# A change to a kernel

A Trainium2 kernel in Tile for eight cores. Each change is traced through the code before it is run; then its result is given, and at the end why.

## The reference

~~~python
import numpy as np
import jax
import jax.numpy as jnp
def _softmax(x, axis=-1):
    return jax.nn.softmax(x, axis=axis)
def _gelu(x):
    return jax.nn.gelu(x, approximate=True)
def _silu(x):
    return jax.nn.silu(x)
def _sigmoid(x):
    return jax.nn.sigmoid(x)
def _layernorm(x, axis=-1, eps=1e-05):
    m = jnp.mean(x, axis=axis, keepdims=True)
    v = jnp.var(x, axis=axis, keepdims=True)
    return (x - m) / jnp.sqrt(v + eps)
def _scatter_add(tgt, idx, src, axis=0):
    return tgt.at[idx].add(src)
def _segment_sum(src, seg, n):
    return jax.ops.segment_sum(src, seg, n)
kernel_name = 'mk_flamingo_gated_d1_seqx_r2_df3764'
def setup_float32(seed: int=0):
    np.random.seed(seed)
    _w = jnp.asarray
    def _rec_inputs():
        import jax
        import jax.numpy as jnp
        _rk = jax.random.key(0)
        x = 7.22e-05 + 1 * jax.random.normal(jax.random.fold_in(_rk, 1), (16, 256, 512), jnp.float32)
        _lenS = 256 - jax.random.randint(jax.random.fold_in(_rk, 7), (16,), 0, max(1, 256 // 4) + 1, jnp.int32)
        _lenS2 = 256 - jax.random.randint(jax.random.fold_in(_rk, 8), (16,), 0, max(1, 256 // 4) + 1, jnp.int32)
        _ctx_1024P = jax.random.normal(jax.random.fold_in(_rk, 11), (16, 16, 512), jnp.float32)
        _ctx_1024c = jax.random.dirichlet(jax.random.fold_in(_rk, 511), 0.3 * jnp.ones((16,), jnp.float32), (16, 256))
        _ctx_1024t = jnp.einsum('bsk,bkd->bsd', _ctx_1024c, _ctx_1024P)
        _ctx_1024t = _ctx_1024t * jax.lax.rsqrt(jnp.mean(jnp.square(_ctx_1024t)) + 1e-12) * 0.953939
        ctx_1024 = 4.13588e-05 + 0.999923 * (_ctx_1024t + 0.3 * jax.random.normal(jax.random.fold_in(_rk, 611), (16, 256, 512), jnp.float32))
        _g = jax.random.normal(jax.random.fold_in(_rk, 9001), (2, 1), jnp.float32)
        _g = jnp.sign(_g) * jnp.maximum(jnp.abs(_g), 1.0) + (_g == 0) * 1.0
        g_xattn = _g[0]
        g_ffn = _g[1]
        return (x, ctx_1024, g_xattn, g_ffn)
    x, ctx_1024, g_xattn, g_ffn = _rec_inputs()
    def _L0_xattn_setup():
        import jax, jax.numpy as jnp
        import numpy as np
        EMBED_DIM = 512
        B, QL, KL = (4, 1024, 1024)
        key = jax.random.key(0)
        k1, k2, k3, k4 = jax.random.split(key, 4)
        hidden_states = jax.random.normal(k1, (B, QL, EMBED_DIM), dtype=jnp.float32)
        decoder_hidden_states = jax.random.normal(k2, (B, KL, EMBED_DIM), dtype=jnp.float32)
        Wq = jax.random.normal(k3, (EMBED_DIM, EMBED_DIM), dtype=jnp.float32) * (1.0 / np.sqrt(EMBED_DIM))
        Wkv = jax.random.normal(k4, (EMBED_DIM, 2 * EMBED_DIM), dtype=jnp.float32) * (1.0 / np.sqrt(EMBED_DIM))
        return {'hidden_states': hidden_states, 'decoder_hidden_states': decoder_hidden_states, 'Wq': Wq, 'Wkv': Wkv}
    _L0_xattn_all = _L0_xattn_setup()
    _L0_xattn_in = {k: v for k, v in _L0_xattn_all.items() if k in ('Wq', 'Wkv')}
    del _L0_xattn_all
    def _L0_ffn_setup():
        import jax, jax.numpy as jnp
        import numpy as np
        K = 2
        key = jax.random.key(0)
        ks = jax.random.split(key, 9)
        B, S, D, O, E = (4, 512, 512, 512, 8)
        sc = 0.02
        return {'x': jax.random.normal(ks[0], (B, S, D), dtype=jnp.float32), 'gate_w': jax.random.normal(ks[1], (D, E), dtype=jnp.float32) * sc, 'gate_b': jax.random.normal(ks[2], (E,), dtype=jnp.float32) * sc, 'w1': jax.random.normal(ks[3], (E, D, O), dtype=jnp.float32) * sc, 'b1': jax.random.normal(ks[4], (E, O), dtype=jnp.float32) * sc, 'w2': jax.random.normal(ks[5], (E, O, O), dtype=jnp.float32) * sc, 'b2': jax.random.normal(ks[6], (E, O), dtype=jnp.float32) * sc, 'w3': jax.random.normal(ks[7], (E, O, O), dtype=jnp.float32) * sc, 'b3': jax.random.normal(ks[8], (E, O), dtype=jnp.float32) * sc}
    _L0_ffn_all = _L0_ffn_setup()
    _L0_ffn_in = {k: v for k, v in _L0_ffn_all.items() if k in ('gate_w', 'gate_b', 'w1', 'b1', 'w2', 'b2', 'w3', 'b3')}
    del _L0_ffn_all
    return {'x': x, 'ctx_1024': ctx_1024, 'g_xattn': g_xattn, 'g_ffn': g_ffn, 'L0_xattn_Wq': _L0_xattn_in['Wq'], 'L0_xattn_Wkv': _L0_xattn_in['Wkv'], 'L0_ffn_gate_w': _L0_ffn_in['gate_w'], 'L0_ffn_gate_b': _L0_ffn_in['gate_b'], 'L0_ffn_w1': _L0_ffn_in['w1'], 'L0_ffn_b1': _L0_ffn_in['b1'], 'L0_ffn_w2': _L0_ffn_in['w2'], 'L0_ffn_b2': _L0_ffn_in['b2'], 'L0_ffn_w3': _L0_ffn_in['w3'], 'L0_ffn_b3': _L0_ffn_in['b3']}
def reference_float32(x, ctx_1024, g_xattn, g_ffn, L0_xattn_Wq, L0_xattn_Wkv, L0_ffn_gate_w, L0_ffn_gate_b, L0_ffn_w1, L0_ffn_b1, L0_ffn_w2, L0_ffn_b2, L0_ffn_w3, L0_ffn_b3):
    import jax
    import jax.numpy as jnp
    def _L0_xattn_ref(hidden_states, decoder_hidden_states, Wq, Wkv):
        import jax, jax.numpy as jnp
        import numpy as np
        EMBED_DIM = 512
        B, QL, KL = (4, 1024, 1024)
        d = Wq.shape[0]
        scale = 1.0 / np.sqrt(d)
        query = hidden_states @ Wq
        kv = decoder_hidden_states @ Wkv
        key, value = jnp.split(kv, 2, axis=-1)
        scores = jnp.einsum('bqd,bkd->bqk', query, key) * scale
        w = jax.nn.softmax(scores, axis=-1)
        return jnp.einsum('bqk,bkd->bqd', w, value)
    def _L0_ffn_ref(x, gate_w, gate_b, w1, b1, w2, b2, w3, b3):
        import jax, jax.numpy as jnp
        import numpy as np
        K = 2
        E = gate_w.shape[-1]
        logits = jnp.einsum('bsd,de->bse', x, gate_w) + gate_b
        probs = jax.nn.softmax(logits, axis=1)
        vals, idx = jax.lax.top_k(probs, K)
        h = jax.nn.relu(jnp.einsum('bsd,edo->ebso', x, w1) + b1[:, None, None, :])
        h = jax.nn.relu(jnp.einsum('ebso,eop->ebsp', h, w2) + b2[:, None, None, :])
        y = jax.nn.relu(jnp.einsum('ebso,eop->ebsp', h, w3) + b3[:, None, None, :])
        onehot = jax.nn.one_hot(idx, E, dtype=x.dtype)
        w_tok = jnp.einsum('bske,bsk->bse', onehot, vals)
        ind = onehot.max(axis=2)
        v = jnp.einsum('ebso,bse->eo', y, w_tok)
        out = jnp.einsum('bse,eo->bso', ind, v)
        return out
    x = x + jnp.tanh(g_xattn[0]) * _L0_xattn_ref(_layernorm(x, axis=-1), ctx_1024, L0_xattn_Wq, L0_xattn_Wkv)
    x = x + jnp.tanh(g_ffn[0]) * _L0_ffn_ref(_layernorm(x, axis=-1), L0_ffn_gate_w, L0_ffn_gate_b, L0_ffn_w1, L0_ffn_b1, L0_ffn_w2, L0_ffn_b2, L0_ffn_w3, L0_ffn_b3)
    return x
_drawn_inputs = setup_float32
def setup_float32(seed=0):
    import zlib
    import numpy as np
    out = dict(_drawn_inputs(seed))
    spreads = {}
    factors = {'L0_ffn_gate_b': 64.0, 'L0_ffn_w1': 3.963, 'L0_ffn_b1': 8.0, 'L0_ffn_b2': 3.525}
    for name, (base, spread) in spreads.items():
        noise = np.random.default_rng([zlib.crc32(name.encode()), seed]).standard_normal(out[name].shape)
        drawn = base * np.exp(spread * noise) if base else spread * noise
        out[name] = jnp.asarray(drawn.astype(out[name].dtype))
    for name, factor in factors.items():
        out[name] = (out[name] * factor).astype(out[name].dtype)
    return out
def setup_inputs():
    return {k: jnp.asarray(v).astype(jnp.bfloat16) for k, v in setup_float32(0).items()}
def reference(**inputs):
    out = reference_float32(**{k: v.astype(jnp.float32) for k, v in inputs.items()})
    return jax.tree.map(lambda v: v.astype(jnp.bfloat16), out)
~~~

## The kernel

This version passes the check below.

~~~python
from contextlib import ExitStack
from concourse import mybir
import concourse.bass as bass
from concourse.masks import make_identity
F32 = mybir.dt.float32
I32 = mybir.dt.int32
BF = mybir.dt.bfloat16
FH = mybir.dt.float16
AF = mybir.ActivationFunctionType
OP = mybir.AluOpType
AX = mybir.AxisListType
ET = mybir.EngineType
E = 8
SL = 56
BLK = 5 * SL
NCOL = 296
XC = 128
DC = 8 * SL
ALL = [list(range(8))]
def input_shard_spec():
    r = ("core_a", "core_b", "hbm")
    return {"x": (r, None, None), "ctx_1024": (r, None, None)}
def kernel(tc, ins, outs):
    nc = tc.nc
    out = outs[0][:].flatten_outer_dims()
    x = ins["x"][:].flatten_outer_dims()
    ctx = ins["ctx_1024"][:].flatten_outer_dims()
    scale = 512 ** -0.5
    with ExitStack() as st:
        cst = st.enter_context(tc.tile_pool(name="cst", bufs=1))
        sm = st.enter_context(tc.tile_pool(name="sm", bufs=4))
        ps = st.enter_context(tc.tile_pool(name="ps", bufs=1, space=bass.MemoryType.PSUM))
        def T(shape, dt, name):
            return cst.tile(shape, dt, name=name)
        def pmm(name="mm"):
            return ps.tile([128, 512], F32, tag="mm", name=name, bufs=5)
        def ptp(shape, dt):
            return ps.tile(shape, dt, tag="tp", name="tp", bufs=3)
        xs = T([128, 4, 512], BF, "xs")
        cs = T([128, 4, 512], BF, "cs")
        wq = T([128, 4, 512], BF, "wq")
        wkv = T([128, 4, 1024], BF, "wkv")
        gw = T([128, 4, 8], BF, "gw")
        g2 = T([128, 2], BF, "g2")
        brow = T([12, 128], BF, "brow")
        wkvd = ins["L0_xattn_Wkv"][:].rearrange("(c p) d -> p c d", p=128)
        def rows(t, b):
            return t[256 * b : 256 * b + 256, :].rearrange("(c p) d -> p c d", p=128)
        nc.sync.dma_start(out=xs[:, 0:2, :], in_=rows(x, 0))
        nc.scalar.dma_start(out=cs[:, 0:2, :], in_=rows(ctx, 0))
        nc.sync.dma_start(out=wkv[:, :, 0:256], in_=wkvd[:, :, 0:256])
        nc.sync.dma_start(out=wkv[:, :, 256:512], in_=wkvd[:, :, 256:512])
        nc.sync.dma_start(out=wq[:], in_=ins["L0_xattn_Wq"][:].rearrange("(c p) d -> p c d", p=128))
        for i, n in enumerate(("g_xattn", "g_ffn")):
            nc.scalar.dma_start(out=g2[:, i : i + 1], in_=ins[n][:].unsqueeze(0).to_broadcast([128, 1]))
        nc.sync.dma_start(out=xs[:, 2:4, :], in_=rows(x, 1))
        nc.sync.dma_start(out=wkv[:, :, 512:1024], in_=wkvd[:, :, 512:1024])
        nc.sync.dma_start(out=cs[:, 2:4, :], in_=rows(ctx, 1))
        nc.sync.dma_start(out=gw[:], in_=ins["L0_ffn_gate_w"][:].rearrange("(c p) e -> p c e", p=128))
        pid = nc.sync.partition_id()
        for i, n in enumerate(("L0_ffn_b1", "L0_ffn_b2", "L0_ffn_b3")):
            nc.sync.dma_start(out=brow[4 * i : 4 * i + 4, :], in_=ins[n][:][bass.ds(pid, 1), :].rearrange("e (c p) -> (e c) p", p=128))
        W = {}
        for l in (1, 2, 3):
            W[l] = T([128, 4, 512], BF, f"w{l}")
            nc.sync.dma_start(out=W[l][:], in_=ins[f"L0_ffn_w{l}"][:][bass.ds(pid, 1), :, :].rearrange("e (c p) d -> p (e c) d", p=128))
        st.enter_context(tc.manual_schedule(engines={ET.PE, ET.Activation, ET.DVE, ET.Pool}))
        idf = T([128, 128], F32, "idf")
        idb = T([128, 128], BF, "idb")
        idh = T([128, 128], FH, "idh")
        mhalf = T([128, 2], F32, "mhalf")
        nc.vector.memset(mhalf[:], -0.5)
        zero = T([128, 512], BF, "zero")
        nc.vector.memset(zero[:], 0.0)
        make_identity(nc, idf[:])
        nc.vector.tensor_copy(out=idb[:], in_=idf[:])
        nc.vector.tensor_copy(out=idh[:], in_=idf[:])
        warm = T([128, 2], F32, "warm")
        ones = T([128, 128], FH, "ones")
        half = T([128, 128], BF, "half")
        nc.vector.memset(ones[:], 1.0)
        nc.vector.memset(half[:], 0.5)
        upper = T([128, 128], BF, "upper")
        nc.gpsimd.affine_select(out=upper[:], in_=ones[:], pattern=[[1, 128]], compare_op=OP.is_gt, fill=0.0, base=0, channel_multiplier=-1)
        nc.gpsimd.affine_select(out=upper[:], in_=upper[:], pattern=[[1, 128]], compare_op=OP.not_equal, fill=-1024.0, base=0, channel_multiplier=-1)
        iota = T([128, SL], FH, "iota")
        nc.gpsimd.iota(iota[:], pattern=[[1, SL]], base=-1024, channel_multiplier=0, allow_small_or_imprecise_dtypes=True)
        tg = T([128, 2], F32, "tg")
        m8 = [T([128, 2, 8], F32, f"m8{b}") for b in range(2)]
        dense, send, recv, every = [], [], [], []
        for b in range(2):
            send.append(send[0] if b else [T([128, 8, 5, SL], BF, f"send{j}") for j in range(2)])
            recv.append([T([128, 8, 5, SL], BF, f"recv{b}{j}") for j in range(2)])
            every.append(T([128, 8, 2, 512], BF, f"every{b}"))
            dense.append([T([128, 5, DC], BF, f"dense{b}{j}") for j in range(2)])
        cnts = [T([128, 2, 8], I32, f"cnts{b}") for b in range(2)]
        rcnt = [T([128, 8, 2], I32, f"rcnt{b}") for b in range(2)]
        one8 = T([1, 8], F32, "one8")
        nc.vector.memset(one8[:], 1.0)
        indp = T([128, 4, 32], BF, "indp")
        vrep = T([128, 4, 4, 32], F32, "vrep")
        indT = T([128, 4, 128], BF, "indT")
        indall = T([128, 8, 4, 128], BF, "indall")
        vacc = T([128, 4, 5], F32, "vacc")
        wall = T([128, 8, 4], FH, "wall")
        wsend = T([128, 8, 4], FH, "wsend")
        over = T([1, 8], F32, "over")
        limit = T([1, 2, 8], F32, "limit")
        nc.vector.memset(vacc[:, :, 4:5], 0.0)
        nc.vector.memset(limit[:, :, 0:4], SL / 2)
        nc.vector.memset(limit[:, 0, 4:8], NCOL / 2)
        nc.vector.memset(limit[:, 1, 4:8], (NCOL + XC) / 2)
        vown = T([128, 4], F32, "vown")
        vall = [T([128, 8, 2], F32, f"vall{hf}") for hf in range(2)]
        wsum = T([128, 4], F32, "wsum")
        bias = T([128, 3, 4], F32, "bias")
        nb3 = T([128, 4], F32, "nb3")
        h = T([128, 4, 512], FH, "h")
        hT = T([128, 4, 512], FH, "hT")
        cT = T([128, 4, 512], BF, "cT")
        qT = T([128, 4, 512], FH, "qT")
        kT = T([128, 4, 512], FH, "kT")
        v = T([128, 4, 512], FH, "v")
        P = T([128, 4, 256], FH, "P")
        PT = T([128, 2, 2, 256], FH, "PT")
        dg = T([128, 4, 128], FH, "dg")
        x1b = T([128, 4, 512], BF, "x1b")
        h2 = T([128, 4, 512], FH, "h2")
        h2T = T([128, 4, 512], FH, "h2T")
        ind = T([128, 4, 8], BF, "ind")
        hs = [[[T([128, 4, NCOL], BF, f"h{l}{j}{b}") for j in range(2)] for b in range(l + 1)] for l in range(2)]
        wtok = T([128, 4, 8], FH, "wtok")
        cc = st.enter_context(tc.collective(
            replica_groups=ALL, sems=12, stream="all",
            shared_outs=[t[:] for t in (*recv[0], *recv[1], *every, *rcnt, indall, wall, *vall)]))
        def bcast(i, dst, src, **pat):
            inc = cc.remote_dma_broadcast_einops(dst, src, remote_sem=cc.sems[i], **pat)
            cc.wait_inc(cc.sems[i], inc, acquire=[dst])
        def mmgroup(out, pairs):
            for i, (l, r) in enumerate(pairs):
                nc.tensor.matmul(out, lhsT=l, rhs=r, start=(i == 0), stop=(i == len(pairs) - 1))
        def stats(srcs, between=None):
            st6 = sm.tile([128, 2, 6], F32, tag="st6", name="st6")
            mv = sm.tile([128, 2, 2], F32, tag="mv", name="mv")
            rs = sm.tile([128, 2], F32, tag="rs", name="rs")
            for j in range(2):
                nc.vector.bn_stats(out=st6[:, j, :], in_=srcs[j])
                if j == 0 and between:
                    between()
            for j in range(2):
                nc.vector.bn_aggr(out=mv[:, j, :], in_=st6[:, j, :])
            nc.vector.tensor_scalar(out=rs[:], in0=mv[:, :, 1], scalar1=1e-5, scalar2=None, op0=OP.add)
            nc.gpsimd.tensor_tensor(out=rs[:], in0=rs[:], in1=mhalf[:], op=OP.pow)
            return mv, rs
        def normalize(dst, src, mv, rs, j):
            nc.vector.tensor_scalar(out=dst, in0=src, scalar1=mv[:, j, 0:1], scalar2=rs[:, j : j + 1], op0=OP.subtract, op1=OP.mult)
        def transpose4(src, dst, c, ident, dt, copy):
            pt = ptp([128, 4, 128], dt)
            for k in range(4):
                nc.tensor.transpose(pt[:, k, :], src[:, c, 128 * k : 128 * k + 128], ident[:])
            copy(out=dst[:, :, 128 * c : 128 * c + 128], in_=pt[:])
        def trC(c):
            transpose4(cs, cT, c, idb, BF, nc.vector.tensor_copy if c == 1 else nc.scalar.copy)
        def trC_mm(c):
            pt = ptp([128, 4, 128], BF)
            for k in range(4):
                nc.tensor.transpose(pt[:, k, :], cs[:, c, 128 * k : 128 * k + 128], idb[:])
            return pt
        def stats1(b, between=None):
            return stats([xs[:, 2 * b + j, :] for j in range(2)], between)
        def norm1(b, mv, rs):
            for j in range(2):
                normalize(h[:, 2 * b + j, :], xs[:, 2 * b + j, :], mv, rs, j)
        def trH(c):
            transpose4(h, hT, c, idh, FH, nc.vector.tensor_copy)
        def proj_mm(w, src, b, o2, js=(0, 1), p=None):
            p = p or pmm()
            for j in js:
                o = 128 * (2 * o2 + j)
                mmgroup(p[:, 256 * j : 256 * j + 256], [(w[:, k, o : o + 128], src[:, k, 256 * b : 256 * b + 256]) for k in range(4)])
            return p
        def proj_out(p, dst, b, o2, copy, **kw):
            copy(out=dst[:, 2 * o2 : 2 * o2 + 2, 256 * b : 256 * b + 256], in_=p[:].rearrange("p (j t) -> p j t", j=2), **kw)
        def proj(w, src, dst, b, o2, copy, **kw):
            proj_out(proj_mm(w, src, b, o2), dst, b, o2, copy, **kw)
        def K(b, o2):
            proj(wkv, cT, kT, b, o2, nc.scalar.copy)
        def Q(b, o2, dve):
            if dve:
                proj(wq, hT, qT, b, o2, lambda out, in_: nc.vector.tensor_scalar_mul(out=out, in0=in_, scalar1=scale))
            else:
                proj(wq, hT, qT, b, o2, nc.scalar.mul, mul=scale)
        def Q1(b, p):
            t = slice(256 * b, 256 * b + 256)
            nc.scalar.mul(out=qT[:, 2, t], in_=p[:, 0:256], mul=scale)
            nc.vector.tensor_scalar_mul(out=qT[:, 3, t], in0=p[:, 256:512], scalar1=scale)
        def SC(b):
            ps = [pmm("sc") for _ in range(2)]
            for o2 in range(2):
                for j in range(2):
                    q = 2 * b + j
                    for o in (2 * o2, 2 * o2 + 1):
                        nc.tensor.matmul(ps[j][:, 0:256], lhsT=qT[:, o, 128 * q : 128 * q + 128], rhs=kT[:, o, 256 * b : 256 * b + 256], start=(o == 0), stop=(o == 3))
            return ps
        def smax(b, ps):
            nmx = sm.tile([128, 2], F32, tag="nmx", name="nmx")
            for j in range(2):
                nc.vector.reduce_max(out=nmx[:, j : j + 1], in_=ps[j][:, 0:256], axis=AX.X, negate=True)
            return nmx
        def softmax(b, ps, nmx):
            for j in range(2):
                rsum = sm.tile([128, 1], F32, tag="rsum", name="rsum")
                nc.scalar.activation(out=P[:, 2 * b + j, :], in_=ps[j][:, 0:256], func=AF.Exp, bias=nmx[:, j : j + 1], scale=1.0, accum_out=rsum[:])
                nc.vector.reciprocal(out=rsum[:], in_=rsum[:])
                nc.vector.tensor_scalar(out=dg[:, 2 * b + j, :], in0=idh[:], scalar1=rsum[:], scalar2=tg[:, 0:1], op0=OP.mult, op1=OP.mult)
        def V(c):
            p = pmm("pv")
            mmgroup(p[:], [(cT[:, k, 128 * c : 128 * c + 128], wkv[:, k, 512:1024]) for k in range(4)])
            nc.scalar.copy(out=v[:, c, :], in_=p[:])
        def PTr(b):
            pt = ptp([128, 2, 2, 128], F32)
            for j in range(2):
                for k in range(2):
                    nc.tensor.matmul(pt[:, k, j, :], lhsT=P[:, 2 * b + j, 128 * k : 128 * k + 128], rhs=dg[:, 2 * b + j, :], start=True, stop=True)
            copy0 = nc.scalar.copy if b else nc.vector.tensor_copy
            copy0(out=PT[:, b, 0], in_=pt[:, 0].rearrange("p j q -> p (j q)"))
            nc.vector.tensor_copy(out=PT[:, b, 1], in_=pt[:, 1].rearrange("p j q -> p (j q)"))
        def PV0(b):
            pas = []
            for j in range(2):
                pa = pmm("pa")
                nc.tensor.matmul(pa[:], lhsT=idb[:], rhs=xs[:, 2 * b + j, :], start=True, stop=False)
                pas.append(pa)
            return pas
        def PV(b, pas):
            for j in range(2):
                for k in range(2):
                    nc.tensor.matmul(pas[j][:], lhsT=PT[:, b, k, 128 * j : 128 * j + 128], rhs=v[:, 2 * b + k, :], start=False, stop=(k == 1))
        def warmup(n):
            pw = pmm("pw")
            for _ in range(n):
                nc.tensor.matmul(pw[:], lhsT=zero[:, 0:128], rhs=zero[:], start=True, stop=True)
        def ln2(b, pas):
            mv, rs = stats([p[:] for p in pas])
            normalize(h2[:, 2 * b, :], pas[0][:], mv, rs, 0)
            if b == 0:
                nm = sm.tile([128, 1], F32, tag="nm", name="nm")
                nc.gpsimd.tensor_scalar(out=nm[:], in0=mv[:, 1, 0:1], scalar1=rs[:, 1:2], scalar2=-1.0, op0=OP.mult, op1=OP.mult)
                nc.scalar.activation(out=h2[:, 2 * b + 1, :], in_=pas[1][:], func=AF.Identity, bias=nm[:], scale=rs[:, 1:2])
            else:
                normalize(h2[:, 2 * b + 1, :], pas[1][:], mv, rs, 1)
        def x1copy(b, pas):
            for j in range(2):
                nc.scalar.copy(out=x1b[:, 2 * b + j, :], in_=pas[j][:])
        def trH2(b, j):
            transpose4(h2, h2T, 2 * b + j, idh, FH, nc.vector.tensor_copy if b or j else nc.scalar.copy)
        def LG(b):
            lg = pmm("lg")
            mmgroup(lg[0:8, 0:256], [(gw[:, k, :], h2T[:, k, 256 * b : 256 * b + 256]) for k in range(4)])
            lmx = sm.tile([8, 1], F32, tag="lmx", name="lmx")
            ls = sm.tile([8, 1], F32, tag="ls", name="ls")
            pr = sm.tile([8, 256], F32, tag="pr", name="pr", bufs=2)
            nc.vector.reduce_max(out=lmx[:], in_=lg[0:8, 0:256], axis=AX.X, negate=True)
            nc.scalar.activation(out=pr[:], in_=lg[0:8, 0:256], func=AF.Exp, bias=lmx[:], scale=1.0, accum_out=ls[:])
            return pr, ls
        def D8(pr, ls):
            d8 = sm.tile([8, 8], F32, tag="d8", name="d8")
            nc.vector.reciprocal(out=ls[:], in_=ls[:])
            nc.vector.tensor_scalar_mul(out=d8[:], in0=idf[0:8, 0:8], scalar1=ls[:])
            return pr, d8
        def PR(b, pr, d8):
            pp = ptp([128, 2, 8], F32)
            for j in range(2):
                nc.tensor.matmul(pp[:, j, :], lhsT=pr[:, 128 * j : 128 * j + 128], rhs=d8[:], start=True, stop=True)
            prt = sm.tile([128, 2, 8], F32, tag="prt", name="prt")
            sel = sm.tile([128, 2, 8], F32, tag="selm", name="selm")
            nc.vector.tensor_copy(out=prt[:], in_=pp[:])
            for j in range(2):
                nc.vector.max(out=m8[b][:, j, :], in_=prt[:, j, :])
            nc.vector.memset(m8[b][:, :, 2:8], -1.0)
            for j in range(2):
                nc.vector.match_replace(out=sel[:, j, :], in_to_replace=m8[b][:, j, :], in_values=prt[:, j, :], imm_value=-2.0)
            ib = ind[:, 2 * b : 2 * b + 2, :]
            nc.vector.tensor_scalar(out=ib, in0=sel[:], scalar1=-1.5, scalar2=None, op0=OP.is_lt)
            return prt
        def POS(b, prt):
            ib = ind[:, 2 * b : 2 * b + 2, :]
            pc = ptp([128, 2, 2, 8], F32)
            nc.tensor.matmul(pc[:, 0], lhsT=upper[:], rhs=ib, start=True, stop=True)
            nc.tensor.matmul(pc[:, 1], lhsT=half[:], rhs=ib, start=True, stop=True)
            Ss = []
            for j in range(2):
                S = sm.tile([128, 8, SL], FH, tag="S", name="S", bufs=2)
                nc.vector.tensor_tensor(out=S[:], in0=iota[:].unsqueeze(1).to_broadcast([128, 8, SL]), in1=pc[:, 0, j, :].unsqueeze(2).to_broadcast([128, 8, SL]), op=OP.is_equal)
                Ss.append(S)
                if j == 0:
                    nc.vector.tensor_scalar(out=cnts[b][:], in0=pc[:, 1], scalar1=0.25, scalar2=None, op0=OP.add)
                    nc.vector.tensor_tensor(out=wtok[:, 2 * b : 2 * b + 2, :], in0=prt[:], in1=ib, op=OP.mult)
            bcast(b, rcnt[b][:], cnts[b][:], rearrange="R p c S -> S p R c")
            nc.gpsimd.tensor_copy(out=indp[:, 2 * b : 2 * b + 2, 0:8], in_=ib)
            nc.gpsimd.tensor_copy(out=wsend[:, :, 2 * b : 2 * b + 2], in_=wtok[:, 2 * b : 2 * b + 2, :].rearrange("p c e -> p e c"))
            return Ss
        def SEL(b, j, S):
            c = 2 * b + j
            for k in range(5):
                p = pmm("sel")
                if k < 4:
                    nc.tensor.matmul(p[:, 0 : 8 * SL], lhsT=h2[:, c, 128 * k : 128 * k + 128], rhs=S[:], start=True, stop=True)
                else:
                    for e in range(8):
                        nc.tensor.matmul(p[:, SL * e : SL * e + SL], lhsT=wtok[:, c, e : e + 1].to_broadcast([128, 128]), rhs=S[:, e, :], start=True, stop=True)
                (nc.vector.tensor_copy if k % 2 else nc.scalar.copy)(out=send[b][j][:, :, k, :], in_=p[:, 0 : 8 * SL].rearrange("p (e s) -> p e s", e=8))
        def SEND(b, j):
            fl = lambda t: t[:].rearrange("p r k s -> p r (k s)")
            bcast(2 + 2 * b + j, fl(recv[b][j]), fl(send[b][j]), rearrange="R p S f -> S p R f")
        def X1(b):
            bcast(6 + b, every[b][:].rearrange("p r c d -> p r (c d)"), x1b[:, 2 * b : 2 * b + 2, :].rearrange("p c d -> p (c d)"), repeat="R p f -> S p R f")
        def offsets(b):
            offs = []
            for j in range(2):
                inc = sm.tile([1, 8], F32, tag="inc", name="inc")
                off = sm.tile([1, 8], I32, tag="off", name="off")
                rc = rcnt[b][0:1, :, j]
                nc.vector.tensor_tensor_scan(out=inc[:], data0=one8[:], data1=rc, initial=0.0, op0=OP.mult, op1=OP.add)
                nc.vector.memset(off[:, 0:1], 0)
                nc.vector.tensor_scalar(out=off[:, 1:8], in0=inc[:, 0:7], scalar1=2.0, scalar2=float(DC - SL), op0=OP.mult, op1=OP.min)
                offs.append((off, inc))
            return offs
        def overflow(b, offs):
            for j, (_, inc) in enumerate(offs):
                i = 2 * b + j
                nc.vector.reduce_max(out=over[:, i : i + 1], in_=rcnt[b][0:1, :, j], axis=AX.X)
                nc.vector.tensor_copy(out=over[:, 4 + i : 5 + i], in_=inc[:, 7:8])
        def compact(b, j, offs):
            et = ((ET.Pool, ET.Activation), (ET.DVE, ET.Pool))[b][j]
            copy = ((nc.gpsimd.tensor_copy, nc.scalar.copy), (nc.vector.tensor_copy, nc.gpsimd.tensor_copy))[b][j]
            _, rg = nc.values_load_multi_w_load_instructions(offs[j][0][:], engines=[et], min_val=0, max_val=DC - SL, skip_runtime_bounds_check_because="clipped to DC - SL")
            for r in range(8):
                dst = dense[b][j][:, :, 0:SL] if r == 0 else dense[b][j][:, :, bass.ds(rg[r], SL)]
                copy(out=dst, in_=recv[b][j][:, r])
        def layer(b, l, j, os=range(4)):
            src = (dense[b][j], hs[0][0][j])[l]
            for o in os:
                p = pmm("ff")
                mmgroup(p[:, 0:NCOL], [(W[l + 1][:, k, 128 * o : 128 * o + 128], src[:, k, 0:NCOL]) for k in range(4)])
                nc.scalar.activation(out=hs[l][b * l][j][:, o, :], in_=p[:, 0:NCOL], func=AF.Relu, bias=bias[:, l, o : o + 1], scale=1.0)
        def layer3(b, j, os=range(4)):
            for o in os:
                p = pmm("ff")
                mmgroup(p[:, 0:NCOL], [(W[3][:, k, 128 * o : 128 * o + 128], hs[1][b][j][:, k, 0:NCOL]) for k in range(4)])
                junk = sm.tile([128, NCOL], BF, tag="junk", name="junk")
                nc.vector.scalar_tensor_tensor(out=junk[:], in0=p[:, 0:NCOL], scalar=nb3[:, o : o + 1], in1=dense[b][j][:, 4, 0:NCOL], op0=OP.max, op1=OP.mult, accum_out=vacc[:, o, 2 * b + j : 2 * b + j + 1])
        def long_lists():
            xw = T([128, 1], F32, "xw")
            xall = wkv[:].rearrange("p c d -> p (c d)")[:, 0 : 20 * XC].rearrange("p (k n s) -> p k n s", k=5, n=4)
            for b in range(2):
                for j in range(2):
                    nc.scalar.copy(out=xall[:, :, 2 * b + j], in_=dense[b][j][:, :, NCOL : NCOL + XC])
            xall = xall.rearrange("p k n s -> p k (n s)")
            for l, (src, dst) in enumerate(((xall, cT), (cT, cs), (cs, None))):
                for o in range(4):
                    p = ptp([128, 512], F32)
                    mmgroup(p[:], [(W[l + 1][:, k, 128 * o : 128 * o + 128], src[:, k, :]) for k in range(4)])
                    if l < 2:
                        nc.scalar.activation(out=dst[:, o, :], in_=p[:], func=AF.Relu, bias=bias[:, l, o : o + 1], scale=1.0)
                    else:
                        nc.vector.scalar_tensor_tensor(out=qT[:, 0, :], in0=p[:], scalar=nb3[:, o : o + 1], in1=xall[:, 4, :], op0=OP.max, op1=OP.mult, accum_out=vacc[:, o, 4:5])
            nc.vector.reduce_sum(out=xw[:], in_=xall[:, 4, :], axis=AX.X)
            nc.vector.tensor_add(out=wst[:], in0=wst[:], in1=xw[:])
        def dense_path():
            for b in range(2):
                for j in range(2):
                    nc.vector.memset(dense[b][j][:, 4, :], 0.0)
            nc.vector.memset(vacc[:], 0.0)
            nc.vector.memset(wst[:], 0.0)
            vs = T([128, 4], F32, "vs")
            ws = T([128, 1], F32, "ws")
            vt = T([128, 4], F32, "vt")
            wt = T([128, 1], F32, "wt")
            wc = T([128, 4], FH, "wc")
            nc.vector.memset(vs[:], 0.0)
            nc.vector.memset(ws[:], 0.0)
            with tc.For_i(0, 8) as r:
                nc.vector.tensor_copy(out=wc[:].unsqueeze(1), in_=wall[:, bass.ds(r, 1), :])
                for b in range(2):
                    nc.vector.tensor_copy(out=xs[:, 2 * b : 2 * b + 2, :].unsqueeze(1), in_=every[b][:, bass.ds(r, 1)])
                for b in range(2):
                    norm1(b, *stats1(b))
                for c in range(4):
                    trH(c)
                p = ptp([128, 512], F32)
                for c in range(4):
                    nc.tensor.matmul(p[:, 128 * c : 128 * c + 128], lhsT=wc[:, c : c + 1].to_broadcast([128, 128]), rhs=idh[:], start=True, stop=True)
                wr = kT[:, 0, :]
                nc.vector.tensor_copy(out=wr, in_=p[:])
                for l, (src, dst) in enumerate(((hT, cT), (cT, cs), (cs, None))):
                    for o in range(4):
                        p = ptp([128, 512], F32)
                        mmgroup(p[:], [(W[l + 1][:, k, 128 * o : 128 * o + 128], src[:, k, :]) for k in range(4)])
                        if l < 2:
                            nc.scalar.activation(out=dst[:, o, :], in_=p[:], func=AF.Relu, bias=bias[:, l, o : o + 1], scale=1.0)
                        else:
                            nc.vector.scalar_tensor_tensor(out=qT[:, 0, :], in0=p[:], scalar=nb3[:, o : o + 1], in1=wr, op0=OP.max, op1=OP.mult, accum_out=vt[:, o : o + 1])
                nc.vector.reduce_sum(out=wt[:], in_=wr, axis=AX.X)
                nc.vector.tensor_add(out=vs[:], in0=vs[:], in1=vt[:])
                nc.vector.tensor_add(out=ws[:], in0=ws[:], in1=wt[:])
            nc.vector.scalar_tensor_tensor(out=vacc[:, :, 4], in0=bias[:, 2, :], scalar=ws[:], in1=vs[:], op0=OP.mult, op1=OP.add)
        def weights(b):
            for j in range(2):
                nc.vector.reduce_sum(out=wsum[:, 2 * b + j : 2 * b + j + 1], in_=dense[b][j][:, 4, 0:NCOL], axis=AX.X)
        nc.scalar.activation(out=warm[:], in_=mhalf[:], func=AF.Exp)
        warmup(7)
        trC(0)
        l0 = stats1(0)
        trC(1)
        K(0, 0)
        norm1(0, *l0)
        trH(0)
        trH(1)
        K(0, 1)
        l1 = stats1(1)
        Q(0, 0, True)
        nc.scalar.activation(out=tg[:], in_=g2[:], func=AF.Tanh)
        Q1(0, proj_mm(wq, hT, 0, 1))
        nc.gpsimd.memset(indp[:], 0.0)
        for j in range(2):
            nc.gpsimd.memset(dense[0][j][:], 0.0)
        sc0 = SC(0)
        m0 = smax(0, sc0)
        softmax(0, sc0, m0)
        V(0)
        V(1)
        t2 = trC_mm(2)
        PTr(0)
        nc.scalar.copy(out=cT[:, :, 256:384], in_=t2[:])
        trC(3)
        pa0 = PV0(0)
        norm1(1, *l1)
        PV(0, pa0)
        K(1, 0)
        ln2(0, pa0)
        K(1, 1)
        nc.gpsimd.memset(vrep[:], 0.0)
        nc.gpsimd.memset(indT[:], 0.0)
        for j in range(2):
            nc.gpsimd.memset(dense[1][j][:], 0.0)
        trH(2)
        trH2(0, 0)
        trH2(0, 1)
        trH(3)
        x1copy(0, pa0)
        lg0 = LG(0)
        V(2)
        bT = ptp([128, 12], BF)
        nc.tensor.transpose(bT[:], brow[:], idb[0:12, 0:12])
        lg0 = D8(*lg0)
        prt0 = PR(0, *lg0)
        Q(1, 0, False)
        S0 = POS(0, prt0)
        q11 = proj_mm(wq, hT, 1, 1, (0,))
        SEL(0, 0, S0[0])
        SEND(0, 0)
        proj_mm(wq, hT, 1, 1, (1,), q11)
        Q1(1, q11)
        SEL(0, 1, S0[1])
        SEND(0, 1)
        X1(0)
        off0 = offsets(0)
        sc1 = SC(1)
        m1 = smax(1, sc1)
        softmax(1, sc1, m1)
        V(3)
        nc.scalar.copy(out=bias[:].rearrange("p l c -> p (l c)"), in_=bT[:])
        nc.scalar.mul(out=nb3[:], in_=bT[:, 8:12], mul=-1.0)
        PTr(1)
        pa1 = PV0(1)
        PV(1, pa1)
        warmup(2)
        compact(0, 0, off0)
        ln2(1, pa1)
        compact(0, 1, off0)
        layer(0, 0, 0)
        trH2(1, 0)
        layer(0, 0, 1, (0,))
        trH2(1, 1)
        layer(0, 0, 1, (1,))
        lg1 = LG(1)
        lg1 = D8(*lg1)
        layer(0, 0, 1, (2, 3))
        layer(0, 1, 0, (0,))
        x1copy(1, pa1)
        prt1 = PR(1, *lg1)
        layer(0, 1, 0, (1, 2))
        S1 = POS(1, prt1)
        layer(0, 1, 0, (3,))
        SEL(1, 0, S1[0])
        SEND(1, 0)
        SEL(1, 1, S1[1])
        SEND(1, 1)
        bcast(11, wall[:], wsend[:], rearrange="R p S f -> S p R f")
        X1(1)
        layer(0, 1, 1)
        off1 = offsets(1)
        compact(1, 1, off1)
        compact(1, 0, off1)
        pit = ptp([128, 128], BF)
        nc.tensor.transpose(pit[:], indp[:].rearrange("p c e -> p (c e)"), idb[:])
        for c in range(4):
            rw = slice(32 * c, 32 * c + 32)
            nc.vector.tensor_copy(out=indT[rw, c, :], in_=pit[rw, :])
        bcast(8, indall[:].rearrange("p r c t -> p r (c t)"), indT[:].rearrange("p c t -> p (c t)"), repeat="R p f -> S p R f")
        layer3(0, 0, (0, 1))
        layer3(0, 1, (0, 1))
        overflow(0, off0)
        overflow(1, off1)
        weights(0)
        weights(1)
        flag = sm.tile([1, 2], I32, tag="flag", name="flag")
        exceed = sm.tile([1, 2, 8], F32, tag="exceed", name="exceed")
        nc.vector.tensor_tensor(out=exceed[:], in0=over[:].unsqueeze(1).to_broadcast([1, 2, 8]), in1=limit[:], op=OP.is_gt)
        nc.vector.reduce_max(out=flag[:], in_=exceed[:], axis=AX.X)
        for l in range(2):
            for j in range(2):
                layer(1, l, j)
        wst = sm.tile([128, 1], F32, tag="wst", name="wst")
        nc.vector.reduce_sum(out=wst[:], in_=wsum[:], axis=AX.X)
        def sendv(hf):
            o = slice(2 * hf, 2 * hf + 2)
            nc.vector.reduce_sum(out=vown[:, o], in_=vacc[:, o, :], axis=AX.X)
            nc.vector.scalar_tensor_tensor(out=vown[:, o], in0=bias[:, 2, o], scalar=wst[:], in1=vown[:, o], op0=OP.mult, op1=OP.add)
            bcast((9, 10)[hf], vall[hf][:], vown[:, o], repeat="R p f -> S p R f")
        engines = [ET.PE, ET.Activation, ET.DVE, ET.Pool, ET.SP]
        any_over = nc.values_load(flag[0:1, 0:1], min_val=0, max_val=1, engines=engines)
        with tc.If(any_over > 0, preferred_fallthrough_block=False):
            long_lists()
            chunk_over = nc.values_load(flag[0:1, 1:2], min_val=0, max_val=1, engines=engines)
            with tc.If(chunk_over > 0):
                dense_path()
        for j in range(2):
            layer3(1, j, (0, 1))
        sendv(0)
        vb = T([128, 512], BF, "vb")
        outv = out.rearrange("(r c p) d -> p r c d", r=8, c=4)
        def vcopy(hf):
            nc.vector.tensor_copy(out=vrep[:, 2 * hf : 2 * hf + 2, :, 0:8], in_=vall[hf][:].rearrange("p e o -> p o e").unsqueeze(2).to_broadcast([128, 2, 4, 8]))
        def vrows(hf):
            vp = ptp([128, 256], F32)
            for o in range(2):
                nc.tensor.transpose(vp[:, 128 * o : 128 * o + 128], vrep[:, 2 * hf + o].rearrange("p g e -> p (g e)"), idf[:])
            nc.scalar.activation(out=vb[:, 256 * hf : 256 * hf + 256], in_=vp[:], func=AF.Copy, scale=tg[:, 1:2])
        def xr(hf, c, r):
            return every[c // 2][:, r : r + 2, c % 2, 256 * hf : 256 * hf + 256]
        def rows2(p):
            return p[:].rearrange("p (r d) -> p r d", r=2)
        late = [(b, j, o) for b in range(2) for j in range(2) for o in (2, 3)]
        for n, (b, j, o) in enumerate(late[:6]):
            if n == 4:
                vcopy(0)
            if n == 5:
                vrows(0)
            layer3(b, j, (o,))
        blocks = [t[:, a : a + 2, :].rearrange("p a (b d) -> p (a b) d", d=256) for t in (xs, cs, cT, wq) for a in (0, 2)]
        blocks += [wkv[:, a, :].rearrange("p (b d) -> p b d", d=256) for a in range(4)]
        for hf in range(2):
            for i in range(16):
                if hf == 0 and i in (6, 9):
                    b, j, o = late[4 + i // 3]
                    layer3(b, j, (o,))
                    if i == 9:
                        sendv(1)
                if hf == 0 and i == 13:
                    vcopy(1)
                if hf == 0 and i == 14:
                    vrows(1)
                c, r = divmod(2 * i, 8)
                if i % 2 == 0:
                    ob = blocks[(8 * hf + i // 2) % len(blocks)]
                act = i % 2 == 1
                split = i in ((5, 9, 13), (3, 7, 11))[hf]
                po = pmm("po")
                for j in range(2):
                    if act and not split:
                        nc.tensor.matmul(po[:, 256 * j : 256 * j + 256], lhsT=idb[:], rhs=xr(hf, c, r)[:, j], start=True, stop=False)
                    nc.tensor.matmul(po[:, 256 * j : 256 * j + 256], lhsT=indall[:, r + j, c, :], rhs=vb[:, 256 * hf : 256 * hf + 256], start=split or not act, stop=True)
                o2 = ob[:, r % 4 : r % 4 + 2, :]
                if split:
                    add = sm.tile([128, 512], F32, tag="add", name="add", bufs=3)
                    nc.scalar.copy(out=add[:], in_=po[:])
                    nc.gpsimd.tensor_tensor(out=o2, in0=rows2(add), in1=xr(hf, c, r), op=OP.add)
                elif act:
                    nc.scalar.copy(out=o2, in_=rows2(po))
                else:
                    nc.vector.tensor_tensor(out=o2, in0=rows2(po), in1=xr(hf, c, r), op=OP.add)
                d = slice(256 * hf, 256 * hf + 256)
                if hf == 0 and i < 6:
                    nc.sync.dma_start(out=outv[:, r : r + 2, c, d], in_=o2)
                elif i % 2:
                    nc.sync.dma_start(out=outv[:, r - 2 : r + 2, c, d], in_=ob)
~~~

## The check

Each version is built for the chip and then run in the instruction-level simulator with its race detector on. The run must end, and the outputs must be finite and agree with the reference within bounds. A version can fail by a data race, a semaphore race, a deadlock, NaN or inf, wrong values, a read of memory that it has not written, or a refusal by the build. The simulator fills memory that was never written with NaN and refuses most reads of bytes that still belong to an earlier tile. Tile gives a tile its slot at its first write; tiles of one tag take their slots in the order in which the code first writes them, while other ready work may be reordered; a deadlock over slots is found when the kernel is built.

## Change 1, to the kernel above

~~~diff
--- before.py
+++ after.py
@@ -561,38 +561,36 @@
             layer3(b, j, (o,))
         blocks = [t[:, a : a + 2, :].rearrange("p a (b d) -> p (a b) d", d=256) for t in (xs, cs, cT, wq) for a in (0, 2)]
         blocks += [wkv[:, a, :].rearrange("p (b d) -> p b d", d=256) for a in range(4)]
-        for hf in range(2):
-            for i in range(16):
-                if hf == 0 and i in (6, 9):
-                    b, j, o = late[4 + i // 3]
-                    layer3(b, j, (o,))
-                    if i == 9:
-                        sendv(1)
-                if hf == 0 and i == 13:
-                    vcopy(1)
-                if hf == 0 and i == 14:
-                    vrows(1)
-                c, r = divmod(2 * i, 8)
-                if i % 2 == 0:
-                    ob = blocks[(8 * hf + i // 2) % len(blocks)]
-                act = i % 2 == 1
-                split = i in ((5, 9, 13), (3, 7, 11))[hf]
-                po = pmm("po")
-                for j in range(2):
-                    if act and not split:
-                        nc.tensor.matmul(po[:, 256 * j : 256 * j + 256], lhsT=idb[:], rhs=xr(hf, c, r)[:, j], start=True, stop=False)
-                    nc.tensor.matmul(po[:, 256 * j : 256 * j + 256], lhsT=indall[:, r + j, c, :], rhs=vb[:, 256 * hf : 256 * hf + 256], start=split or not act, stop=True)
-                o2 = ob[:, r % 4 : r % 4 + 2, :]
-                if split:
-                    add = sm.tile([128, 512], F32, tag="add", name="add", bufs=3)
-                    nc.scalar.copy(out=add[:], in_=po[:])
-                    nc.gpsimd.tensor_tensor(out=o2, in0=rows2(add), in1=xr(hf, c, r), op=OP.add)
-                elif act:
-                    nc.scalar.copy(out=o2, in_=rows2(po))
-                else:
-                    nc.vector.tensor_tensor(out=o2, in0=rows2(po), in1=xr(hf, c, r), op=OP.add)
-                d = slice(256 * hf, 256 * hf + 256)
-                if hf == 0 and i < 6:
-                    nc.sync.dma_start(out=outv[:, r : r + 2, c, d], in_=o2)
-                elif i % 2:
-                    nc.sync.dma_start(out=outv[:, r - 2 : r + 2, c, d], in_=ob)
+        kinds = "PDPDDPDADPADDDPADDADDDAPADDDDADD"
+        order = (1, 3, 0, 4, 2, 6, 7, 5, 8, 10, 11, 9, 12, 13, 15, 14, 16, 17, 18, 19, 20, 22, 21, 24, 25, 26, 23, 27, 29, 28, 30, 31)
+        stores = []
+        for n, kind in enumerate(kinds):
+            hf, i = divmod(n, 16)
+            if n in (4, 7):
+                b, j, o = late[6 + (n == 7)]
+                layer3(b, j, (o,))
+                if n == 7:
+                    sendv(1)
+            if n == 12:
+                vcopy(1)
+            if n == 15:
+                vrows(1)
+            c, r = divmod(2 * i, 8)
+            o2 = blocks[n // 2 % len(blocks)][:, 2 * (n % 2) : 2 * (n % 2) + 2, :]
+            po = pmm("po")
+            for j in range(2):
+                if kind == "A":
+                    nc.tensor.matmul(po[:, 256 * j : 256 * j + 256], lhsT=idb[:], rhs=xr(hf, c, r)[:, j], start=True, stop=False)
+                nc.tensor.matmul(po[:, 256 * j : 256 * j + 256], lhsT=indall[:, r + j, c, :], rhs=vb[:, 256 * hf : 256 * hf + 256], start=kind != "A", stop=True)
+            if kind == "P":
+                add = sm.tile([128, 512], F32, tag="add", name="add", bufs=3)
+                nc.scalar.copy(out=add[:], in_=po[:])
+                nc.gpsimd.tensor_tensor(out=o2, in0=rows2(add), in1=xr(hf, c, r), op=OP.add)
+            elif kind == "A":
+                nc.scalar.copy(out=o2, in_=rows2(po))
+            else:
+                nc.vector.tensor_tensor(out=o2, in0=rows2(po), in1=xr(hf, c, r), op=OP.add)
+            stores.append((outv[:, r : r + 2, c, 256 * hf : 256 * hf + 256], o2))
+            while order and order[0] <= n:
+                nc.sync.dma_start(out=stores[order[0]][0], in_=stores[order[0]][1])
+                order = order[1:]
~~~

### Trace

1. The diff, in order. (a) The two nested output loops become one loop over n = 0..31, with `hf, i = divmod(n, 16)`, `kinds` choosing the way out of PSUM, and `order` choosing the store sequence. (b) The last two `layer3` calls and `sendv(1)` move from i = 6, 9 to n = 4, 7. They touch tag "mm", `vacc`, `vown`, `vall[1]` and `cc.sems[10]`. (c) `vcopy(1)` moves from 13 to 12 and `vrows(1)` from 14 to 15. They touch `vrep`, tag "tp" and `vb[:, 256:512]`. (d) `o2` is taken from `blocks` by n. (e) Matmul start flags follow `kind`. (f) Kinds P, A, D use tag "add" plus Pool, ACT, or DVE. (g) Stores become 32 half-block DMAs, drained by a while loop.

2. Lengths. `kinds` grouped by four is PDPD DPDA DPAD DDPA DDAD DDAP ADDD DADD, which is 32 characters, so n reaches 31. P falls at n = 0, 2, 5, 9, 14, 23 and A at 7, 10, 15, 18, 22, 24, 29. `order` holds 1 3 0 4 2 6 7 5 8 10 11 9 12 13 15 14, a permutation of 0..15, then 16 17 18 19 20 22 21 24 25 26 23 27 29 28 30 31, a permutation of 16..31. Every store appears once.

3. Could the drain index past `stores`, or leave a store out? At n = 0 the head is 1, so nothing goes out. At n = 1 store 1 goes, and the head becomes 3. At n = 3 stores 3 and 0 go, and the head becomes 4. At n = 4 stores 4 and 2 go. At n = 6 store 6 goes; at n = 7, stores 7 and 5. At n = 26 stores 26 and 23 go; at n = 29, 29 and 28. At n = 31 store 31 goes and the list is empty. The test `order[0] <= n` runs after the append, so `stores` has n + 1 entries and each index exists. Each store is also traced after its writer, so the read-after-write dependency is recorded.

4. Blocks. `blocks` has 4·2 + 4 = 12 entries of [128, 4, 256]. The new index `n // 2 % 12` equals the old `(8 * hf + i // 2) % 12`. The half `2 * (n % 2)` equals the old `r % 4`: i = 5 gives r = 2 and 2, i = 6 gives r = 4 and 0. n = 24..31 wrap onto blocks 0..3, last used by n = 0..7. Are the old contents stored first? Stores 0..7 are all traced by n = 7, and the first overwrite is at n = 24, so each rewrite is a recorded write-after-read on a DMA. Tile puts a wait there, and that wait can be met because the store depends on nothing later.

5. First writes over old contents. `xs`, `cs`, `cT`, `wq`, `wkv` serve as output space, as before, but n = 0 now writes `xs` from Pool instead of DVE. Earlier readers of `xs[:, 0:2]` include `stats1`, `norm1`, `PV0(0)` and the conditional `dense_path`, all earlier in the code. They are same-tile accesses, which Tile tracks whatever the engine. The moved engine needs its own waits, and these come from the tracked history.

6. Destinations. `c, r = divmod(2 * i, 8)`: i = 0 gives c 0, r 0; i = 7 gives c 1, r 6; i = 15 gives c 3, r 6. Each n writes `outv[:, r : r + 2, c, 256 * hf : 256 * hf + 256]`, shape [128, 2, 256], matching `o2`. The 32 regions are disjoint and cover 8·4·2 row/column groups, so on the destination side store order cannot alter the result. Sixteen trips per half times 2 rows gives 32 (r, c) pairs. This is complete.

7. PSUM flags. For P and D each `po` gets two matmuls with start and stop set on columns 0:256 and 256:512 of one bank. The second start clears the bank's written bits, not its data, as the Trainium skill's PSUM page states. Column half 0 is already finished, so nothing is lost. For A the sequence is idb start, indall accumulate for j = 0, then the same for j = 1. The clear at j = 1 follows the complete group j = 0, and no group is left open across it.

8. Is each kind complete? P: ACT copies `po` to `add`, then Pool adds `xr` into `o2`. Pool reads only SBUF (`add`, `every`), so its lack of PSUM access is not touched. D: DVE takes one PSUM and one SBUF input, within the one-PSUM-input rule. A: x is already in the sum through `idb`, and ACT casts it out. None of the three misses or doubles x: only A has the identity matmul and only P and D add `xr`. `rows2(po)` and `xr` are both [128, 2, 256].

9. Moved `layer3` calls. `late` has 8 entries; the loop before handles 0..5. `late[6 + (n == 7)]` gives 6 = (1, 1, 2) at n = 4 and 7 = (1, 1, 3) at n = 7. `sendv(1)` then reduces `vacc[:, 2:4, :]`, whose columns for all (b, j) are written by the eight late calls and column 4 by the memset or a long path. Nothing is read before it is written. `wst` and `vown` are as before.

10. Is `vb`'s second half ready? `vcopy(1)` at n = 12 follows `sendv(1)` at n = 7; `vrows(1)` at n = 15 precedes that trip's matmuls. The first use of `vb[:, 256:512]` is at n = 16, where hf becomes 1. n = 15 uses columns 0:256, written by `vrows(0)`. `vrep`'s planes 2:4 are separate from those transposed for half 0.

11. Could an engine queue block in a cycle? PE, ACT, DVE and Pool keep program order under `manual_schedule`. "mm" has 5 slots: at n = 4 the sequence is po3, ff, po4. Every slot is freed by an ACT or DVE read traced earlier than the write that needs it. "add" has 3 slots; the fourth P (n = 9) waits for the Pool add of n = 0, whose inputs lie entirely before it. DVE's wait in `vcopy(1)` needs all cores' `sendv(1)`, which is traced at n = 7 and depends only on work up to there. The stores on SP that are traced ahead of it wait on n ≤ 6 only. Each edge points backwards in the trace, across cores too, so no cycle forms.

12. Semaphores. `cc.sems[10]` still has a single `bcast`; indices 0..11 are otherwise unchanged. How `wait_inc` places its wait is not printed; the diff alters only its position, and its single incrementer stays single.

13. Weighing. No certain or possible fault was found. The riskiest new access is the write at n = 24 onto block 0 while its permuted store might be outstanding; the line `while order and order[0] <= n:` has issued stores 0 and 1 by n = 3, so the overwrite has a recorded reader to wait for. A small remainder lies in the unprinted broadcast machinery. The forecast is that this version passes.

Verdict before the run: it passes the check (chance of passing: 90 in 100).

### Result

The version passed the check.

## Why change 1 passed

A near version gave wrong values:

~~~text
AssertionError: relative error 5.787769e-01 > 2e-2
assert 0.578776931214345 < 0.02
~~~

From that version to this one:

~~~diff
--- before.py
+++ after.py
@@ -592,4 +592,5 @@
                 nc.vector.tensor_tensor(out=o2, in0=rows2(po), in1=xr(hf, c, r), op=OP.add)
             stores.append((outv[:, r : r + 2, c, 256 * hf : 256 * hf + 256], o2))
-        for n in order:
-            nc.sync.dma_start(out=stores[n][0], in_=stores[n][1])
+            while order and order[0] <= n:
+                nc.sync.dma_start(out=stores[order[0]][0], in_=stores[order[0]][1])
+                order = order[1:]
~~~

The easiest place to break is the reuse of `blocks`. It has 12 entries and each trip fills half of one, so `blocks[n // 2 % len(blocks)]` returns at n = 24..31 to blocks 0..3, which n = 0..7 filled. Each store of those first eight must stand in the code before its block is written again. `while order and order[0] <= n:` drains inside the trip: stores 1, 3, 0, 4, 2, 6, 7 and 5 are all out by the end of n = 7. Tile then records each write at n = 24..31 as following an earlier read, and orders it. This rule is from the code and from how Tile tracks accesses in program order.

The near version differs only there: `for n in order:` issues every store after the loop. Stores 0..7 then read blocks already rewritten for n = 24..31, so 8 of 32 output regions receive another region's sums. Every access is ordered and every byte written, so the message is `relative error 5.787769e-01 > 2e-2`, not a race. The old kernel wrapped at the same place but stored within the trips.

On a chip. No chip run of this version is shown, and a pass in the simulator leaves that open.

The trace in hindsight. The forecast was right. Steps 3 and 4 decided it: stores 0..7 are out by n = 7, and the first rewrite is at n = 24; both recount correctly. Step 12 is false in "its single incrementer stays single". Each core makes one `bcast` call on `cc.sems[10]`, but eight senders push, and `vall[1]` is in `shared_outs`. Steps 12 and 13 rested on unprinted broadcast machinery; `cc.wait_inc` executes nothing itself and makes later accesses of `vall[1]` wait. The pass settles these doubts for the simulator.

To carry over. When stores are gathered or reordered away from the trips that fill a rotating set of buffers, find the trip where the index wraps and check that every store of the old contents is issued in the code before that write.
